# A change to a kernel

A Trainium2 kernel in raw Bass. Each change is traced through the code before it is run; then its result is given, and at the end why.

## The inputs

From the reference program:

~~~python
kernel_name = 'mk_sandwich_d1_jaxref_r8_21e0ab'
~~~

The reference program's inputs, by name, type and shape:

~~~text
L0_attn_x: float32 [4, 1024, 128]
L0_attn_Wq: float32 [128, 128]
L0_attn_bq: float32 [128]
L0_attn_Wk: float32 [128, 128]
L0_attn_bk: float32 [128]
L0_attn_Wv: float32 [128, 128]
L0_attn_bv: float32 [128]
L0_attn_Wo: float32 [128, 128]
L0_attn_bo: float32 [128]
L0_ffn_Wq: float32 [128, 128]
L0_ffn_bq: float32 [128]
L0_ffn_Wk: float32 [128, 128]
L0_ffn_bk: float32 [128]
L0_ffn_Wv: float32 [128, 128]
L0_ffn_bv: float32 [128]
L0_ffn_Wo: float32 [128, 128]
L0_ffn_bo: float32 [128]
L0_ffn_ln1_g: float32 [128]
L0_ffn_ln1_b: float32 [128]
L0_ffn_ln2_g: float32 [128]
L0_ffn_ln2_b: float32 [128]
L0_ffn_gate_w: float32 [128, 8]
L0_ffn_gate_b: float32 [8]
L0_ffn_W1: float32 [8, 128, 512]
L0_ffn_b1: float32 [8, 512]
L0_ffn_W2: float32 [8, 512, 128]
L0_ffn_b2: float32 [8, 128]
~~~

## The kernel

This version passes the check below. Parts that the changes do not touch are left out, as marked.

~~~python
from contextlib import ExitStack
import concourse.bass as bass
from concourse import mybir
F32 = mybir.dt.float32
F32R = mybir.dt.float32r
BF16 = mybir.dt.bfloat16
ALU = mybir.AluOpType
ACT = mybir.ActivationFunctionType
AX = mybir.AxisListType
P = 128
D = 128
B, T = 4, 1024
# ... lines 13 to 15 left out
GH = 4
G = H // GH
S = B * G
HW = P // GH
SCALE = DH ** -0.5
EPS = 1e-5
E, FF = 8, 512
FT = FF // P
HALF = 512
HQ = HALF // P
BIG = -1.0e30
ROW_BIAS = 3 * DH
ROW_MAX = 3 * DH + 2
def slopes():
# ... lines 30 to 38 stand in the diff
        self.chunks = []
        for qt in range(TB):
            for kh in range(2):
# ... lines 42 to 50 stand in the diff
                self.quads.append((qh, kt))
        self.diagonals = [t for t, (qh, kt) in enumerate(self.quads) if causal and kt * P >= qh * HALF]
        self.na = len(self.chunks)
        self.nq = len(self.quads)
        self.nb = GH * self.nq
        self.half_end = [max(i for i, q in enumerate(self.quads) if q[0] == h) for h in range(2)]
        nq = self.nq
# ... lines 58 to 69 left out
        for i in range(nq):
            first, last = (0, a_steps) if i < a_steps else (a_steps, nq)
# ... lines 72 to 76 left out
    def interleave(self, bs, ass):
        out = []
        nb, na = len(bs), len(ass)
        for i in range(nb):
            out += ass[na * i // nb:na * (i + 1) // nb]
            out.append(bs[i])
        return out if nb else list(ass)
    def body(self, do_proj=True, do_a1=True, do_a2=True):
        out = []
        for i in range(self.nq):
            q = i + self.lead
# ... lines 88 to 94 stand in the diff
                if at == i and do_proj:
                    out.append(("proj", 3, n))
            if i in self.o_steps:
# ... lines 98 to 108 stand in the diff
        return {step: place for place, step in enumerate(order)}
    def prologue(self):
        out = [("proj", 0, n) for n in range(4)]
        ahead = [("proj", s, n) for s in (1, 2) for n in range(4)]
        early = 5 if self.causal else 8
        out += self.interleave(ahead[:early], [("a", 0, c) for c in range(self.na)])
        out += [("m", 0, 0), ("mtr", 0, 0), ("mtr", 0, 1)]
        bs = [("b", 0, i) for i in range(GH * self.lead)]
        out += self.interleave(bs[:GH] + ahead[early:], [("a", 1, c) for c in range(self.a_next)])
        out += bs[GH:] + [("pv", 0, 0)]
# ... lines 119 to 126 stand in the diff
    def __mul__(self, k):
        if k not in self.kept:
            self.kept[k] = self.eng.snap(self.value * k)
        return self.kept[k]
# ... lines 131 to 137 left out
class Slot:
# ... lines 139 to 144 left out
    def count(self, per, more=0):
        return self.batch * (G * per) + (self.g * per + more)
def three(pe, out, a, b, start=True, stop=True):
    pe.matmul(out, a[0], b[0], start=start, stop=False)
# ... lines 149 to 155 stand in the diff
        def sb(name, shape, dt=F32):
            return ctx.enter_context(nc.sbuf_tensor(f"{tag}_{name}", shape, dt))
        def sem(name):
# ... lines 159 to 172 stand in the diff
        mhi = sb("mhi", [P, TB, GH], F32R)
        mpad = sb("mpad", [P, TB, P])
        osb = sb("osb", [P, 2, HALF])
        rec = sb("rec", [P, HQ, GH])
        a_bank = [bank(f"a{i}") for i in range(A_BANKS)]
# ... lines 178 to 180 left out
        in_prologue = plan.places(plan.prologue())
        assert len(in_body) % A_BANKS == 0
        proj_made = sem("proj_made")
        proj_read = sem("proj_read")
        split_done = sem("split_done")
# ... lines 186 to 192 stand in the diff
        m_step = sem("m_step")
        m_padded = sem("m_padded")
        m_turned = sem("m_turned")
        fqm_made = sem("fqm_made")
        b_made = sem("b_made")
# ... lines 198 to 205 left out
        def done(eng, semaphore, per, s, i):
            eng.wait_ge(semaphore, (s + 1).count(per, i + 1))
        block = ctx.enter_context(nc.Block())
        def run(eng, emit):
            emit(plan.prologue(), Slot(0, 0), 0, 0, in_prologue, [])
            with eng.Fori(0, B - 1) as batch:
                b = Register(eng, batch)
                for g in range(G):
                    emit(plan.body(), Slot(b, g), b, g, in_body, plan.body())
            before = plan.body()
            for g in range(G):
                s = (B - 1) * G + g
                steps = plan.body(s + 3 < S, s + 1 < S, s + 2 < S)
                emit(steps, Slot(B - 1, g), B - 1, g, in_body, before)
                before = steps
        def where(b, g, ds):
            return (b + (g + ds) // G, (g + ds) % G)
        @block.tensor
        def _(pe):
            for semaphore, per in ((proj_made, 4), (a_made, NA), (m_turned, 2), (b_made, NB),
                                   (pv_done, NQ), (o_turned, 2)):
                pe.sem_inc(semaphore, per)
            def emit(steps, s0, b0, g0, places, before):
# ... lines 229 to 231 left out
                def bank_free(step):
                    place = places[step] - A_BANKS
                    while True:
# ... lines 235 to 237 left out
                        what, ds, n = held[place]
# ... lines 239 to 250 left out
                for what, ds, n in steps:
                    s = s0 + ds
                    if what in RING:
                        bank_free((what, ds, n))
                        misc = a_bank[places[what, ds, n] % A_BANKS]
                    if what == "proj":
                        b, g = where(b0, g0, ds)
                        m, h = 1 - n % 2, n // 2
                        x = [part[:, bass.ds(b * T + h * HALF, HALF)] for part in xT]
                        alibi = causal and m == 1
                        mm = three(pe, misc[:, :], [part[:, m, g, :] for part in w3], x, stop=not alibi)
                        if alibi:
                            mm = pe.matmul(misc[:, :], slope_rows[:, g, :],
# ... lines 264 to 278 stand in the diff
                            pe.wait_ge(init, 4)
                        done(pe, m_padded, 1, s, 0)
                        for i in range(HQ):
                            mm = pe.transpose(misc[:, i * P:(i + 1) * P], mpad[:, n * HQ + i, :], ident[:, :])
# ... lines 283 to 289 stand in the diff
                        back, k = last_user(NB, n, B_BANKS)
                        done(pe, exp_done, NB, s - back, k)
                        q0 = max(qh * HALF, kt * P) if causal else qh * HALF
# ... lines 293 to 299 stand in the diff
                        _, g = where(b0, g0, ds)
                        qh, kt = plan.quads[n]
                        if n == 0:
                            done(pe, v_staged, 1, s, 0)
                        if n == 0 or plan.quads[n - 1][0] != qh:
# ... lines 305 to 310 left out
                        for j in range(GH):
                            mm = pe.matmul(pv_bank[HW * j:HW * (j + 1), HALF - w:HALF],
                                           vst[g % 2][:, kt, j, :], probs[n % PROBS][:, j, 0:w],
                                           start=(kt == 0), stop=(n == plan.half_end[qh]))
                        mm.then_inc(pv_done, 1)
                    elif what == "otr":
                        done(pe, o_read, 2, s, n)
                        for i in range(HQ):
                            mm = pe.transpose(misc[:, i * P:(i + 1) * P], osb[:, n, i * P:(i + 1) * P],
                                              ident[:, :])
                        mm.then_inc(o_turned, 1)
# ... lines 322 to 327 left out
        def _(act):
            for semaphore, per in ((proj_read, 4), (exp_done, NB), (o_read, 2)):
                act.sem_inc(semaphore, per)
            def emit(steps, s0, b0, g0, places, before):
                for what, ds, n in steps:
                    s = s0 + ds
                    if what == "proj":
                        _, g = where(b0, g0, ds)
                        m = 1 - n % 2
                        done(act, proj_made, 4, s, n)
                        done(act, split_done, 4, s, n - 2)
                        misc = a_bank[places[what, ds, n] % A_BANKS]
                        act.activation(u[n % 2][:, :], misc[:, :], ACT.Identity,
# ... lines 341 to 347 stand in the diff
                        done(act, b_made, NB, s, n)
                        if n % GH == 0:
                            done(act, pv_done, NQ, s, t - PROBS)
                        act.activation(probs[t % PROBS][:, j, 0:w], b_bank[n % B_BANKS][:, 0:w],
                                       ACT.Exp).then_inc(exp_done, 1)
                    elif what == "oev":
                        done(act, pv_done, NQ, s, plan.half_end[n])
                        done(act, o_turned, 2, s - 1, n)
                        act.activation(osb[:, n, :], pv_bank[:, :], ACT.Identity).then_inc(o_read, 1)
            run(act, emit)
        @block.vector
        def _(dve):
            for semaphore, per in ((a_read, NA), (m_padded, 1), (fqm_made, 2), (o_done, 2),
                                   (m_step, 2), (o_step, 2)):
                dve.sem_inc(semaphore, per)
            def emit(steps, s0, b0, g0, places, before):
                for what, ds, n in steps:
                    s = s0 + ds
                    b, g = where(b0, g0, ds)
                    if what == "proj" and ds == 0:
                        m, h = 1 - n % 2, n // 2
                        half = slice(h * HALF, (h + 1) * HALF)
                        un = u[n % 2]
                        own = 4 * h + 2 * (n % 2)
                        done(dve, proj_read, 4, s, n)
                        done(dve, split_done, 4, s, n - 1)
                        dve.tensor_copy(hi[:, :], un[:, :]).then_inc(dve_step, 1)
                        dve.wait_ge(dve_step, own + 1)
                        dve.tensor_tensor(part[:, :], hi[:, :].bitcast(F32),
# ... lines 377 to 402 stand in the diff
                        done(dve, m_padded, 1, s - 1, 0)
                        done(dve, m_turned, 2, s - 1, 1)
                        dve.tensor_tensor(mfull[:, :, :], mx[:, 0, :, :], mx[:, 1, :, :],
# ... lines 406 to 413 left out
                    elif what == "mtr":
                        done(dve, m_turned, 2, s, n)
                        misc = a_bank[places[what, ds, n] % A_BANKS]
                        h = slice(n * HALF, (n + 1) * HALF)
                        dve.tensor_tensor(fqm[g % 2][:, h], fq[g][:, h].bitcast(F32), misc[:, :],
                                          ALU.add).then_inc(fqm_made, 1)
                    elif what == "otr":
                        misc = a_bank[places[what, ds, n] % A_BANKS]
# ... lines 422 to 434 left out
        def _(pool):
            for semaphore, per in ((split_done, 4), (v_staged, 1), (masked, len(plan.diagonals))):
                if per:
                    pool.sem_inc(semaphore, per)
            pool.memset(mpad[:, :, :], 0.0).then_inc(init, 1)
            pool.memset(mx[:, :, :, :], -3.0e38).then_inc(init, 1)
# ... lines 441 to 447 left out
            pool.sem_inc(pool_step, count - 2 + count)
            def await_(semaphore, per, s, i):
                done(pool, semaphore, per, s, i)
                pool.sem_inc(pool_passed, 1)
            def stage_values(b, g):
                src = values[:, bass.ds(b * TB, TB), g * GH * DH:(g + 1) * GH * DH]
                pool.tensor_copy(vst[g % 2][:, :, :, 0:DH],
                                 src.rearrange("p t (j c) -> p t j c", j=GH)).then_inc(v_staged, 1)
            def emit(steps, s0, b0, g0, places, before):
                if steps[0][1] == 0 and steps[0][0] == "proj":
                    stage_values(0, 0)
                else:
                    if any(k[0] == "pv" and k[1] == 1 for k in steps):
                        b, g = where(b0, g0, 1)
                        await_(pv_done, NQ, s0 - 1, NQ - 1)
                        stage_values(b, g)
                first = True
                for what, ds, n in steps:
                    s = s0 + ds
                    if what == "b" and n % GH == GH - 1 and n // GH in plan.diagonals:
                        await_(exp_done, NB, s, n)
# ... lines 469 to 475 left out
                    if ds == 3 and first:
                        await_(b_made, NB, s - 4, NB - 1)
                        first = False
                    if places is in_prologue and ds == 0:
                        continue
                    un = u[n % 2]
                    await_(proj_read, 4, s, n)
                    await_(split_done, 4, s, n - 1)
                    step = 4 * h + 2 * (n % 2)
                    half = slice(h * HALF, (h + 1) * HALF)
                    pool.tensor_tensor(hi[:, :], un[:, :], split_sign[:, 2:3].broadcast_to([P, HALF]),
                                       ALU.add).then_inc(pool_step, 1)
                    await_(pool_step, count, s, step)
                    pool.tensor_tensor(part[:, :], hi[:, :].bitcast(F32),
# ... lines 490 to 498 stand in the diff
    "act": {"heads_t": .24, "root1": 1.2, "norm1": 1.5},
    "dve": {"y": .7, "stats1": .85, "scale1": 1.25},
    "pool": {"x1": 1.87},
}
ONLY_SPLIT = {
# ... lines 504 to 508 left out
SPLIT_OFF = {
# ... lines 510 to 514 left out
def rows_pass(nc, tag, heads, x, turned, values, wo, bo, wv, bv, eps, zero, ident, kept=None, kept_u=None, extra=None):
    extra = extra or {}
    with ExitStack() as ctx:
        def sb(name, shape, dt=F32):
            return ctx.enter_context(nc.sbuf_tensor(f"{tag}_{name}", shape, dt))
        def sem(name):
            return ctx.enter_context(nc.semaphore(f"{tag}_{name}"))
        def banks(name):
            return [ctx.enter_context(nc.psum_tensor(f"{tag}_bank_{name}{i}", [P, HQ, P], F32)) for i in range(2)]
# ... lines 524 to 546 left out
        def order(who):
            steps = dict(SPLIT_OFF[who], **JOIN[who]) if join else ONLY_SPLIT[who]
# ... lines 549 to 557 left out
        block = ctx.enter_context(nc.Block())
        @block.sync
        def _(sp):
            extra.get("sync", lambda _: None)(sp)
            if join:
                for n in range(2):
                    sp.dma_start(x_in[n][:, :, :], group(x, n)).then_inc(x_landed[n], 16)
                for n in range(GROUPS):
                    after(sp, "pool", "x1", n)
                    sp.dma_start(group(kept, n), joined[n % 4][:, :, :]).then_inc(kept_landed[n % 4], 16)
                    if n + 2 < GROUPS:
                        sp.dma_start(x_in[n % 2][:, :, :], group(x, n + 2)).then_inc(x_landed[n % 2], 16)
                    after(sp, "act", "norm2", n)
                    sp.dma_start(group(kept_u, n), normed[n % 4][:, :, :]).then_inc(kept_u_landed[n % 4], 16)
                for s in kept_landed + kept_u_landed:
                    sp.wait_ge(s, 16 * GROUPS // 4)
        @block.tensor
        def _(pe):
            extra.get("tensor", lambda _: None)(pe)
            for step, n in order("pe"):
                i = n % 2
                if step == "turn_heads":
                    after(pe, "act", "heads_t", n - 2)
                    for t in range(HQ):
                        mm = pe.transpose(h_bank[i][:, t, :], heads[:, n * HQ + t, :], ident[:, :])
                elif step == "project":
                    after(pe, "act", "heads_t", n)
                    after(pe, "dve", "y", n - 2)
                    for t in range(HQ):
                        mm = pe.matmul(y_bank[i][:, t, :], heads_t[i][:, t * P:(t + 1) * P], wo[:, :],
                                       start=True, stop=True)
                elif step == "turn":
                    after(pe, "act", "norm2", n)
                    after(pe, "act", "turned", n - 2)
                    for t in range(HQ):
                        mm = pe.transpose(n_bank[i][:, t, :], normed[n % 4][:, t, :], ident[:, :])
                elif step == "values":
                    after(pe, "act", "turned", n)
                    after(pe, "dve", "values", n - 2)
                    for t in range(HQ):
                        mm = pe.matmul(v_bank[i][:, t, :], turned32[i][:, t * P:(t + 1) * P], wv[:, :],
                                       start=True, stop=True)
                mm.then_inc(made["pe", step], 1)
                if step == "values":
                    extra.get("tensor_between", lambda *_: None)(pe, n)
# ... lines 603 to 687 left out
        def _(pool):
            extra.get("gpsimd", lambda _: None)(pool)
            for step, n in order("pool"):
                if step == "x1":
                    after(pool, "act", "norm1", n)
                    after(pool, "act", "norm2", n - 4)
                    after(pool, "dve", "stats2", n - 4)
                    pool.wait_ge(x_landed[n % 2], 16 * (n // 2 + 1))
                    if n >= 4:
                        pool.wait_ge(kept_landed[n % 4], 16 * (n // 4))
                    pool.tensor_tensor(joined[n % 4][:, :, :], x_in[n % 2][:, :, :], z[n % 2][:, :, :],
                                       ALU.add).then_inc(made["pool", step], 1)
                else:
                    after(pool, "act", "turned", n)
                    pool.tensor_tensor(turned[0][:, n * HALF:(n + 1) * HALF], turned32[n % 2][:, :],
                                       zero.broadcast_to([P, HALF]), ALU.add).then_inc(made["pool", step], 1)
# ... lines 704 to 711 left out
    def count(self, per, more=0):
# ... lines 713 to 716 left out
ENTER = {
# ... lines 718 to 727 left out
LEAVE = {
# ... lines 729 to 737 left out
HIDDEN = {
# ... lines 739 to 750 left out
OUTPUT = {
# ... lines 752 to 755 left out
def tail(nc, heads, kept_u, kept, out_v, wo, rows, gate_w, ident, rank, pows, b1t, b2, W1, W2):
    with ExitStack() as ctx:
        def sb(name, shape, dt=F32):
            return ctx.enter_context(nc.sbuf_tensor(f"t_{name}", shape, dt))
        def sem(name):
            return ctx.enter_context(nc.semaphore(f"t_{name}"))
        def bank(name):
            return ctx.enter_context(nc.psum_tensor(f"t_bank_{name}", [P, HALF], F32))
# ... lines 764 to 807 left out
        steps = {id(enter): ENTER, id(leave): LEAVE, id(hidden): HIDDEN, id(output): OUTPUT}
        in_sems = [[sem(f"{n}_landed{i}") for i in range(2)] for n in ("heads", "u", "x")]
# ... lines 810 to 816 left out
        dve_passed = sem("dve_passed")
# ... lines 818 to 837 left out
        def run(eng, who, emit):
            def part(windows, now):
                for name, step, d in order(who, windows):
                    emit(name, step, now + d)
            part((-1,), Turn(0, -1))
            part((-1, 0), Turn(0, 0))
            with eng.Fori(0, (NBLK - 2) // 2) as register:
                pair = Register(eng, register)
                for c in (1, 2):
                    part((-1, 0, 1), Turn(pair, c))
            part((0, 1), Turn(0, NBLK - 1))
            part((1,), Turn(0, NBLK))
# ... lines 850 to 855 left out
        block = ctx.enter_context(nc.Block())
        @block.sync
        def _(sp):
            def load(turn, register, c):
                at = bass.ds(register * (2 * HQ) + c * HQ, HQ)
                i = turn.side
                after(sp, enter, "pe", "turn_heads", turn - 2)
                sp.dma_start(heads_in[i][:, :, :], heads[:, at, :]).then_inc(in_sems[0][i], 16)
                after(sp, enter, "pool", "w", turn - 2)
                sp.dma_start(u_in[i][:, :, :], kept_u[:, at, :]).then_inc(in_sems[1][i], 16)
            def load_x(turn, register, c):
                after(sp, leave, "pool", "out", turn - 2)
                sp.dma_start(x_in[turn.side][:, :, :],
                             kept[:, bass.ds(register * (2 * HQ) + c * HQ, HQ), :]).then_inc(in_sems[2][turn.side], 16)
            def store(turn, register, c):
                after(sp, leave, "pool", "out", turn)
                sp.dma_start(out_v[:, bass.ds(register * (2 * HQ) + c * HQ, HQ), :],
                             z_out[turn.side][:, :, :]).then_inc(stored[turn.side], 16)
            load(Turn(0, 0), 0, 0)
            load(Turn(0, 1), 0, 1)
            load_x(Turn(0, 0), 0, 0)
            for e in range(E):
                if e >= 2:
                    sp.wait_ge(w_lo_made, 2 * (e - 1))
                sp.dma_start(raw[0][e % 2][:, :], W1[e]).then_inc(raw_in[e % 2], 16)
                sp.dma_start(raw[1][e % 2][:, :].rearrange("p (t d) -> p t d", t=FT),
                             W2[e].rearrange("(t p) d -> p t d", p=P)).then_inc(raw_in[e % 2], 16)
            with sp.Fori(0, (NBLK - 2) // 2) as register:
                pair = Register(sp, register)
                for c in (1, 2):
                    load(Turn(pair, c + 1), register, c + 1)
                    load_x(Turn(pair, c), register, c)
                    store(Turn(pair, c - 1), register, c - 1)
            load_x(Turn(0, NBLK - 1), 0, NBLK - 1)
            store(Turn(0, NBLK - 2), 0, NBLK - 2)
            store(Turn(0, NBLK - 1), 0, NBLK - 1)
            for s in stored:
                sp.wait_ge(s, 16 * NBLK // 2)
# ... lines 894 to 1017 left out
        def _(dve):
# ... lines 1019 to 1043 left out
            def emit(stage, step, turn):
# ... lines 1045 to 1086 left out
                elif (stage, step) == ("enter", "top0"):
                    pick(0)
                    then("chosen0", dve.tensor_copy(chosen[:, :, :], key[:, :, :]))
                    dve.scalar_tensor_tensor(rest[:, :, :], key[:, :, :], -4.0, rest[:, :, :],
                                             ALU.mult, ALU.add).then_inc(enter["dve"], 1)
# ... lines 1092 to 1139 left out
                elif stage == "output":
# ... lines 1141 to 1144 left out
                    dve.tensor_tensor(acc[i][:, :], acc[i][:, :], weighed[:, :],
                                      ALU.add).then_inc(output["dve"], 1)
            run(dve, "dve", emit)
        @block.gpsimd
        def _(pool):
# ... lines 1150 to 1153 left out
            def passed(*what):
                after(pool, *what)
                pool.sem_inc(pool_passed, 1)
# ... lines 1157 to 1162 left out
            def emit(stage, step, turn):
# ... lines 1164 to 1174 left out
                elif (stage, step) == ("enter", "w"):
# ... lines 1176 to 1179 left out
                    pool.sem_inc(pool_passed, 1)
# ... lines 1181 to 1202 left out
                elif (stage, step) == ("leave", "out"):
                    passed(leave, "dve", "centre2", turn)
                    pool.wait_ge(in_sems[2][i], turn.landed())
                    pool.sem_inc(pool_passed, 1)
                    if not (type(turn.pair) is int and turn.c < 2):
                        pool.wait_ge(stored[i], (turn - 2).landed())
                        pool.sem_inc(pool_passed, 1)
                    binary(z_out[i][:, :, :], z[:, :, :], x_in[i][:, :, :], ALU.add, leave)
                elif stage == "hidden":
                    f, e = int(step[2]), int(step[4:])
                    before, p = (turn, e - 2) if e >= 2 else (turn - 1, E + e - 2)
# ... lines 1214 to 1218 left out
def build(nc, x, w, consts, out):
    with ExitStack() as ctx:
        def sb(name, shape, dt=F32):
            return ctx.enter_context(nc.sbuf_tensor(name, shape, dt))
        def sem(name):
            return ctx.enter_context(nc.semaphore(name))
# ... lines 1225 to 1229 left out
        ident = sb("ident", [P, P])
# ... lines 1231 to 1235 left out
        early = ExitStack()
        def sb_early(name, shape, dt=F32):
            return early.enter_context(nc.sbuf_tensor(name, shape, dt))
        turned = [sb_early(f"turned_{k}", [P, NT * P], F32R) for k in ("hi", "lo")]
        split_sign = sb_early("split_sign", [P, 3])
# ... lines 1241 to 1247 stand in the diff
        wo = [sb_early("wo0", [P, D]), wo1]
        bv = [sb_early(f"bv{i}", [P, D]) for i in range(2)]
        bo0 = sb_early("bo0", [P, D])
        sides = ("L0_attn_", "L0_ffn_")
        with ExitStack() as c2:
            raw = [[c2.enter_context(nc.sbuf_tensor(f"raw{i}{m}", [P, D], F32)) for m in range(2)] for i in range(2)]
            raw_b = c2.enter_context(nc.sbuf_tensor("raw_b", [1, 2, 2, D], F32))
            row3 = c2.enter_context(nc.sbuf_tensor("row3", [1, 2, 2, G, P], F32))
            cols = c2.enter_context(nc.psum_tensor("cols", [P, 2 * 2 * G], F32))
            pads_landed = c2.enter_context(nc.semaphore("pads_landed"))
            others_landed = c2.enter_context(nc.semaphore("others_landed"))
            x_first = c2.enter_context(nc.sbuf_tensor("x_first", [P, NT, D], F32))
# ... lines 1260 to 1270 stand in the diff
                return w[name].rearrange("(a d) -> a d", a=1).broadcast_to([P, n])
            first = [(pow_cols[:, :], consts["pow_cols"]), (ident[:, :], consts["ident"]),
                     (wv[0][:, :], w["L0_attn_Wv"]), (bv[0][:, :], across("L0_attn_bv"))]
            pads = [(raw[i][m][:, :], w[sides[i] + n]) for i in range(2) for m, n in ((0, "Wq"), (1, "Wk"))]
# ... lines 1275 to 1281 stand in the diff
                      (split_sign[:, :], consts["split_sign"]),
                      (rank[:, :], consts["rank"])]
            others += [(t[:, :], across("L0_ffn_" + n)) for n, t in ln_rows.items()]
            def sync(sp):
# ... lines 1286 to 1288 left out
                for dst, src in pads[0::2]:
                    sp.dma_start(dst, src).then_inc(pads_landed, 16)
                for dst, src in others:
                    sp.dma_start(dst, src).then_inc(others_landed, 16)
                sp.wait_ge(others_landed, 16 * len(others))
            def scalar(act):
                for dst, src in first:
                    act.dma_start(dst, src).then_inc(first_landed, 16)
                for dst, src in pads[1::2]:
                    act.dma_start(dst, src).then_inc(pads_landed, 16)
                act.wait_ge(first_landed, 16 * len(first))
            def tensor(pe):
                pe.wait_ge(first_landed, 16 * len(first))
            def vector(dve):
                dve.wait_ge(first_landed, 16 * len(first))
            def gpsimd(pool):
# ... lines 1305 to 1310 stand in the diff
                for i in range(2):
                    for m in range(2):
                        row = row3[0:1, i, m, :, :].rearrange("p g (j r) -> p (g j) r", j=GH)
# ... lines 1314 to 1322 left out
                for i in range(2):
                    for m in range(2):
                        dst = w3_32[i][:, m, :, :].rearrange("p g (j r) -> p (g j) r", j=GH)
                        for k in range(3):
                            pool.tensor_copy(dst[:, :, k * DH:(k + 1) * DH],
                                             raw[i][m][:, :].rearrange("p (h d) -> p h d", h=H)).then_inc(padded, 1)
                for i in range(2):
                    pool.wait_ge(padded, 6 * (i + 1))
# ... lines 1331 to 1339 stand in the diff
                    dve.wait_ge(padded_hi, i + 1)
                    dve.tensor_tensor(w3[i][1][:, :, :, :], w3_32[i][:, :, :, :],
                                      w3[i][0][:, :, :, :].bitcast(F32), ALU.subtract)
            def tensor_between(pe, n):
# ... lines 1344 to 1348 left out
                for i, m, g in columns[(n - 2) * 3:(n - 1) * 3]:
                    c = (i * 2 + m) * G + g
                    mm = pe.matmul(cols[:, c:c + 1], row3[0:1, i, m, g, :], ones_row[0:1, 0:1],
                                   start=True, stop=True)
                    if c == len(columns) - 1:
                        mm.then_inc(turned_in, 1)
# ... lines 1355 to 1358 left out
                    op = act.activation(bias2[i][:, :, :], v[:, i, :, :], ACT.Identity)
                op.then_inc(turned_in, 1)
            extra = dict(sync=sync, scalar=scalar, tensor=tensor, vector=vector, gpsimd=gpsimd,
                         tensor_between=tensor_between, vector_end=vector_end, scalar_end=scalar_end, x_landed=x_landed)
# ... lines 1363 to 1373 stand in the diff
        b1t = sb("b1t", [P, FT, E])
        gate_row = sb("gate_row", [P, E])
        select = sb("select", [E, E, P])
        with ExitStack() as c2:
            b1 = c2.enter_context(nc.sbuf_tensor("b1", [E, FF], F32))
            cols = c2.enter_context(nc.psum_tensor("b1cols", [P, FT, E], F32))
            got = c2.enter_context(nc.semaphore("moe_got"))
            tr = c2.enter_context(nc.semaphore("moe_tr"))
            block = c2.enter_context(nc.Block())
# ... lines 1383 to 1386 left out
            def _(sp):
                for dst, src in wanted:
                    sp.dma_start(dst, src).then_inc(got, 16)
            @block.tensor
            def _(pe):
                pe.wait_ge(got, 16 * len(wanted))
                for f in range(FT):
                    mm = pe.transpose(cols[:, f, :], b1[:, f * P:(f + 1) * P], ident[0:E, 0:E])
                mm.then_inc(tr, 1)
            @block.vector
            def _(dve):
                dve.wait_ge(tr, 1)
                dve.tensor_copy(b1t[:, :, :], cols[:, :, :]).then_inc(tr, 1)
        rows = dict(ln_rows, bo=bo1, gate_b=gate_row, select=select[:, :, :])
# ... lines 1401 to 1408 left out
def shape_constants():
    import numpy as np
    lane = np.arange(P)
# ... lines 1412 to 1417 left out
    for _ in range(3):
        part = (rest.view(np.uint32) & np.uint32(0xFFFF0000)).view(np.float32)
# ... lines 1420 to 1423 left out
    return {
        "ident": np.eye(P, dtype=np.float32),
        "split_sign": -np.stack([query_lo, key_lo, 0 * lane], 1).astype(np.float32),
        "rank": np.tile(np.arange(E, 0, -1, dtype=np.float32), (P, 1)),
        "ones_row": np.ones((1, P), np.float32),
        "pow_cols": np.tile(np.array([EPS, -0.5, np.e, 0.0], np.float32), (P, 1)),
# ... lines 1430 to 1436 stand in the diff
    import concourse.bacc as bacc
    from concourse.bass_utils import run_bass_kernel_spmd
    nc = bacc.Bacc("TRN2", target_bir_lowering=False, num_devices=1)
# ... lines 1440 to 1445 left out
    for name, a in arrays.items():
        aps[name] = nc.dram_tensor(name, a.shape, mybir.dt.from_np(a.dtype), kind="ExternalInput").ap()
    out = nc.dram_tensor("out_0", (B, T, D), F32, kind="ExternalOutput").ap()
    consts = {k[6:]: v for k, v in aps.items() if k.startswith("const_")}
# ... lines 1450 to 1452 left out
~~~

## The check

Each version is built for the chip and then run in the instruction-level simulator with its race detector on. The run must end, and the outputs must be finite and agree with the reference within bounds. A version can fail by a data race, a semaphore race, a deadlock, NaN or inf, wrong values, a read of memory that it has not written, or a refusal by the build. The simulator fills memory that was never written with NaN and refuses most reads of bytes that still belong to an earlier tile.

## Change 1, to the kernel above

~~~diff
--- before.py
+++ after.py
@@ -30,9 +30,11 @@
     start = 2.0 ** (-(2.0 ** (3 - 4)))
     return [start * start ** i for i in range(H)]
 RING = ("a", "proj", "otr", "mtr")
-A_BANKS = 4
-B_BANKS = 3
+A_BANKS = 3
+B_BANKS = 4
 PROBS = 4
+KEYS = 16 * GH
+PAIR = 2 * HW
 class Plan:
     def __init__(self, causal):
         self.causal = causal
@@ -42,9 +44,9 @@
                 n = min(HALF, (qt + 1) * P - kh * HALF) if causal else HALF
                 if n <= 0:
                     continue
-                for j in range(GH):
-                    self.chunks.append((qt, kh, j, n))
-        self.ragged = [i for i, (qt, kh, j, n) in enumerate(self.chunks) if causal and kh * HALF + n == (qt + 1) * P]
+                per = 2 if n <= HALF // 2 else 1
+                for j in (0, 2) if per == 2 else (0, 2, 1, 3):
+                    self.chunks.append((qt, kh, list(range(j, j + per)), n))
         self.quads = []
         for qh in range(2):
             for kt in range((qh + 1) * HQ if causal else TB):
@@ -88,7 +90,14 @@
             ds, q = (0, q) if q < self.nq else (1, q - self.nq)
             bs = [("b", ds, q * GH + j) for j in range(GH)] if ds == 0 or do_a1 else []
             ass = [("a", d, c) for d, c in self.a_of_step[i] if (do_a1 if d == 1 else do_a2)]
-            out += self.interleave(bs, ass)
+            early = len(ass) // 2
+            out += bs + ass[:early]
+            dp, p = (0, i + 1) if i + 1 < self.nq else (1, 0)
+            if dp == 0 or do_a1:
+                out.append(("pv", dp, p))
+                if p in self.half_end:
+                    out.append(("oev", dp, self.half_end.index(p)))
+            out += ass[early:]
             if i == self.m_step and do_a1:
                 out.append(("m", 1, 0))
             for n, at in enumerate(self.proj_steps):
@@ -98,11 +107,6 @@
                 out.append(("otr", 0, self.o_steps.index(i)))
             if i in self.mt_steps and do_a1:
                 out.append(("mtr", 1, self.mt_steps.index(i)))
-            dp, p = (0, i + 1) if i + 1 < self.nq else (1, 0)
-            if dp == 0 or do_a1:
-                out.append(("pv", dp, p))
-                if p in self.half_end:
-                    out.append(("oev", dp, self.half_end.index(p)))
         return out
     def places(self, steps):
         order = [step for step in steps if step[0] in RING]
@@ -119,8 +123,6 @@
         return out
 def last_user(n, i, banks):
     return (0, i - banks) if i >= banks else (1, max(k for k in range(n) if k % banks == i))
-def b_head(n):
-    return (n + 2) % GH
 class Register:
     def __init__(self, eng, value):
         self.eng, self.value, self.kept = eng, value, {}
@@ -149,7 +151,7 @@
     pe.matmul(out, a[0], b[1], start=False, stop=False)
     return pe.matmul(out, a[1], b[0], start=False, stop=stop)
 def attention(nc, tag, plan, xT, values, heads_out, w3, bias2, slope_rows, iota_rows, split_sign,
-              ident, causal_rows):
+              ident, half_ident, half_mask, km):
     causal = plan.causal
     NA, NB, NQ = plan.na, plan.nb, plan.nq
     with ExitStack() as ctx:
@@ -159,14 +161,13 @@
             return ctx.enter_context(nc.semaphore(f"{tag}_{name}"))
         def bank(name):
             return ctx.enter_context(nc.psum_tensor(f"{tag}_{name}", [P, HALF], F32))
-        fk = [sb(f"fk{i}", [P, T], F32R) for i in range(4)]
         fq = [sb(f"fq{i}", [P, T], F32R) for i in range(4)]
         fqm = [sb(f"fqm{i}", [P, T], F32R) for i in range(2)]
         u = [sb(f"u{i}", [P, HALF]) for i in range(2)]
         hi = sb("hi", [P, HALF], F32R)
         part = sb("part", [P, HALF])
         probs = [sb(f"probs{i}", [P, GH, HALF]) for i in range(PROBS)]
-        scrap = [sb(f"scrap{i}", [P, HALF]) for i in range(2)]
+        fk = [sb(f"fk{i}", [P, HALF], F32R) for i in range(2)]
         vst = [sb(f"vst{i}", [P, TB, GH, HW]) for i in range(2)]
         mx = sb("mx", [P, 2, TB, GH])
         mfull = sb("mfull", [P, TB, GH])
@@ -186,7 +187,7 @@
         pool_step = sem("pool_step")
         pool_passed = sem("pool_passed")
         dve_step = sem("dve_step")
-        dve_passed = sem("dve_passed")
+        keys_spread = [sem(f"keys_spread{i}") for i in range(2)]
         v_staged = sem("v_staged")
         a_made = sem("a_made")
         a_read = sem("a_read")
@@ -264,15 +265,24 @@
                                            iota_rows[:, h * HALF:(h + 1) * HALF], start=False, stop=True)
                         mm.then_inc(proj_made, 1)
                     elif what == "a":
-                        qt, kh, j, w = plan.chunks[n]
+                        qt, kh, heads, w = plan.chunks[n]
                         _, g = where(b0, g0, ds)
-                        needs = [max(2 * kh, 2 * (qt // HQ) + 1) for qt, kh, _, _ in plan.chunks[:n + 1]]
-                        if n == 0 or needs[-1] > max(needs[:-1]):
-                            done(pe, split_done, 4, s, needs[-1])
-                        rows = slice(HW * j, HW * (j + 1))
-                        mm = pe.matmul(misc[:, 0:w], fq[g][rows, qt * P:(qt + 1) * P],
-                                       fk[g][rows, kh * HALF:kh * HALF + w],
-                                       start=True, stop=True)
+                        if (qt // HQ, kh) not in [(qt // HQ, kh) for qt, kh, _, _ in plan.chunks[:n]]:
+                            done(pe, split_done, 4, s, 2 * (qt // HQ) + 1)
+                            done(pe, keys_spread[kh], KEYS, s, KEYS - 1)
+                        diagonal = causal and kh * HALF + w == (qt + 1) * P
+                        k = len(heads)
+                        scores = misc[:, 0:k * w].rearrange("p (k w) -> p k w", k=k)
+                        rows = slice(PAIR * (heads[0] // 2), PAIR * (heads[0] // 2 + 1))
+                        first = heads[0] % 2
+                        mm = pe.matmul(scores, fq[g][rows, qt * P:(qt + 1) * P],
+                                       km[g][rows, first:first + k, kh * HALF:kh * HALF + w],
+                                       start=True, stop=not diagonal)
+                        if diagonal:
+                            for i in range(2):
+                                mm = pe.matmul(scores[:, :, w - P:w], half_ident[rows, i, :],
+                                               half_mask[rows, i, None, :].broadcast_to([PAIR, k, P]),
+                                               start=False, stop=(i == 1))
                         mm.then_inc(a_made, 1)
                     elif what == "mtr":
                         if prologue and ds == 0 and n == 0:
@@ -283,7 +293,7 @@
                         mm.then_inc(m_turned, 1)
                     elif what == "b":
                         _, g = where(b0, g0, ds)
-                        t, j = n // GH, b_head(n)
+                        t, j = n // GH, n % GH
                         qh, kt = plan.quads[t]
                         if n == 0 or plan.quads[(n - 1) // GH][0] != qh:
                             done(pe, fqm_made, 2, s, qh)
@@ -293,7 +303,7 @@
                         w = (qh + 1) * HALF - q0
                         out = b_bank[n % B_BANKS]
                         rows = slice(HW * j, HW * (j + 1))
-                        mm = pe.matmul(out[:, 0:w], fk[g][rows, kt * P:(kt + 1) * P],
+                        mm = pe.matmul(out[:, 0:w], km[g][rows, j % 2, kt * P:(kt + 1) * P],
                                        fqm[g % 2][rows, q0:q0 + w], start=True, stop=True)
                         mm.then_inc(b_made, 1)
                     elif what == "pv":
@@ -341,7 +351,7 @@
                                        scale=1.0 if m else SCALE,
                                        bias=bias2[:, m, g:g + 1]).then_inc(proj_read, 1)
                     elif what == "b":
-                        t, j = n // GH, b_head(n)
+                        t, j = n // GH, n % GH
                         qh, kt = plan.quads[t]
                         q0 = max(qh * HALF, kt * P) if causal else qh * HALF
                         w = (qh + 1) * HALF - q0
@@ -377,26 +387,20 @@
                                           split_sign[:, m:m + 1].broadcast_to([P, HALF]),
                                           ALU.mult).then_inc(dve_step, 1)
                         dve.wait_ge(dve_step, own + 2)
-                        dst = fk if m else fq
-                        dve.tensor_tensor(dst[g][:, half], part[:, :], un[:, :], ALU.add).then_inc(split_done, 1)
+                        dst = fk[h][:, :] if m else fq[g][:, half]
+                        dve.tensor_tensor(dst, part[:, :], un[:, :], ALU.add).then_inc(split_done, 1)
                     elif what == "a":
-                        qt, kh, j, w = plan.chunks[n]
+                        qt, kh, heads, w = plan.chunks[n]
                         done(dve, a_made, NA, s, n)
                         if n == 0:
                             if places is in_prologue and ds == 0:
                                 dve.wait_ge(init, 4)
                             done(dve, m_step, 2, s - 1, 0)
-                        scores = a_bank[places[what, ds, n] % A_BANKS][:, 0:w]
-                        if n in plan.ragged:
-                            ragged = plan.ragged.index(n)
-                            if ragged >= 2:
-                                done(dve, a_read, NA, s, plan.ragged[ragged - 2])
-                            dve.sem_inc(dve_passed, 1)
-                            dve.tensor_tensor_reduce(scrap[ragged % 2][:, 0:w], scores, causal_rows[:, HALF - w:HALF], 1.0,
-                                                     -3.0e38, ALU.add, ALU.max,
-                                                     mx[:, kh, qt, j:j + 1]).then_inc(a_read, 1)
-                        else:
-                            dve.tensor_reduce(mx[:, kh, qt, j:j + 1], scores, AX.X, ALU.max).then_inc(a_read, 1)
+                        k = len(heads)
+                        scores = a_bank[places[what, ds, n] % A_BANKS]
+                        dve.tensor_reduce(mx[:, kh, qt, heads[0]:heads[0] + k],
+                                          scores[:, 0:k * w].rearrange("p (k w) -> p k w", k=k),
+                                          AX.X, ALU.max).then_inc(a_read, 1)
                     elif what == "m":
                         done(dve, a_read, NA, s, NA - 1)
                         done(dve, m_step, 2, s - 1, 1)
@@ -490,9 +494,29 @@
                                        split_sign[:, m:m + 1].broadcast_to([P, HALF]),
                                        ALU.mult).then_inc(pool_step, 1)
                     await_(pool_step, count, s, step + 1)
-                    dst = fk if m else fq
-                    pool.tensor_tensor(dst[g][:, half], part[:, :], un[:, :], ALU.add).then_inc(split_done, 1)
+                    if m:
+                        await_(keys_spread[h], KEYS, s - 1, KEYS - 1)
+                    dst = fk[h][:, :] if m else fq[g][:, half]
+                    pool.tensor_tensor(dst, part[:, :], un[:, :], ALU.add).then_inc(split_done, 1)
             run(pool, emit)
+        @block.sync
+        def _(sp):
+            for semaphore in keys_spread:
+                sp.sem_inc(semaphore, KEYS)
+            def emit(steps, s0, b0, g0, places, before):
+                for what, ds, n in steps:
+                    if what != "proj" or n % 2:
+                        continue
+                    s, h = s0 + ds, n // 2
+                    _, g = where(b0, g0, ds)
+                    if ds == 3 and n == 0:
+                        done(sp, b_made, NB, s - 4, NB - 1)
+                    done(sp, split_done, 4, s, n)
+                    for j in range(GH):
+                        rows = slice(HW * j, HW * (j + 1))
+                        sp.dma_start(km[g][rows, j % 2, h * HALF:(h + 1) * HALF].bitcast(F32),
+                                     fk[h][rows, :].bitcast(F32)).then_inc(keys_spread[h], 16)
+            run(sp, emit)
 GROUPS = NT // HQ
 JOIN = {
     "pe": {"turn_heads": 0, "project": .4},
@@ -1241,7 +1265,9 @@
         ones_row = sb_early("ones_row", [1, P])
         slope_rows = sb_early("slope_rows", [6, G, P], BF16)
         iota_rows = sb_early("iota_rows", [6, T], BF16)
-        causal_rows = sb_early("causal_rows", [P, HALF])
+        half_ident = sb_early("half_ident", [P, 2, P], BF16)
+        half_mask = sb_early("half_mask", [P, 2, P], BF16)
+        km = [sb_early(f"km{i}", [P, 2, T], F32R) for i in range(4)]
         w3 = [[sb_early(f"w3_{k}{i}", [P, 2, G, P], F32R) for k in ("hi", "lo")] for i in range(2)]
         bias2 = [sb_early(f"bias2_{i}", [P, 2, G]) for i in range(2)]
         wv = [sb_early(f"wv{i}", [P, D]) for i in range(2)]
@@ -1260,11 +1286,13 @@
             w3_32 = [c2.enter_context(nc.sbuf_tensor(f"w3_32_{i}", [P, 2, G, P], F32)) for i in range(2)]
             padded = c2.enter_context(nc.semaphore("padded"))
             padded_hi = c2.enter_context(nc.semaphore("padded_hi"))
+            cleared = c2.enter_context(nc.semaphore("cleared"))
             zeroed = c2.enter_context(nc.semaphore("zeroed"))
             spread = c2.enter_context(nc.semaphore("spread"))
             turned_in = c2.enter_context(nc.semaphore("turned_in"))
             x_landed = [c2.enter_context(nc.semaphore(f"x_landed{b}")) for b in range(B)]
             first_landed = c2.enter_context(nc.semaphore("first_landed"))
+            f32_mask = c2.enter_context(nc.sbuf_tensor("f32_mask", [P, 2, 2, P], F32))
             f32_slopes = c2.enter_context(nc.sbuf_tensor("f32_slopes", [6, G, P], F32))
             f32_iota = c2.enter_context(nc.sbuf_tensor("f32_iota", [6, T], F32))
             def across(name, n=D):
@@ -1275,7 +1303,7 @@
             pads += [(raw_b[0:1, i, m, :], w[sides[i] + n].rearrange("(a d) -> a d", a=1))
                      for i in range(2) for m, n in ((0, "bq"), (1, "bk"))]
             pads += [(f32_slopes[:, :, :], consts["slope_rows"]), (f32_iota[:, :], consts["iota_rows"]),
-                     (causal_rows[:, HALF - P:HALF], consts["causal"]), (ones_row[:, :], consts["ones_row"])]
+                     (f32_mask[:, :, :, :], consts["half_causal"]), (ones_row[:, :], consts["ones_row"])]
             others = [(wv[1][:, :], w["L0_ffn_Wv"]), (bv[1][:, :], across("L0_ffn_bv")),
                       (wo[0][:, :], w["L0_attn_Wo"]), (bo0[:, :], across("L0_attn_bo")),
                       (wo[1][:, :], w["L0_ffn_Wo"]), (bo1[:, :], across("L0_ffn_bo")),
@@ -1305,6 +1333,8 @@
                 for i in range(2):
                     pool.memset(w3_32[i][:, :, :, :], 0.0)
                 pool.memset(row3[:, :, :, :, :], 0.0).then_inc(zeroed, 1)
+                for i in range(2):
+                    pool.memset(km[i][:, :, :].bitcast(F32), 0.0).then_inc(cleared, 1)
                 pool.wait_ge(zeroed, 1)
                 pool.wait_ge(pads_landed, 16 * len(pads))
                 pool.wait_ge(first_landed, 16 * len(first))
@@ -1331,9 +1361,13 @@
                     pool.tensor_tensor(w3[i][0][:, :, :, :], w3_32[i][:, :, :, :],
                                        pow_cols[:, 3:4, None, None].broadcast_to([P, 2, G, P]),
                                        ALU.add).then_inc(padded_hi, 1)
+                for i in range(2, 4):
+                    pool.memset(km[i][:, :, :].bitcast(F32), 0.0).then_inc(cleared, 1)
+                pool.wait_ge(cleared, 4)
             def vector_end(dve):
                 dve.wait_ge(pads_landed, 16 * len(pads))
-                dve.memset(causal_rows[:, 0:HALF - P], 0.0)
+                dve.tensor_copy(half_ident[:, :, :], f32_mask[:, 0, :, :])
+                dve.tensor_copy(half_mask[:, :, :], f32_mask[:, 1, :, :])
                 dve.tensor_copy(slope_rows[:, :, :], f32_slopes[:, :, :])
                 dve.tensor_copy(iota_rows[:, :], f32_iota[:, :])
                 for i in range(2):
@@ -1363,11 +1397,11 @@
             rows_pass(nc, "first", None, x_first, turned, tokens, None, None, wv[0], bv[0], pow_cols[:, 0:1],
                       pow_cols[:, 3:4], ident, extra=extra)
         attention(nc, "at1", Plan(True), turned, tokens, tokens, w3[0], bias2[0], slope_rows, iota_rows,
-                  split_sign, ident, causal_rows)
+                  split_sign, ident, half_ident, half_mask, km)
         rows_pass(nc, "second", tokens, x_v, turned, tokens, wo[0], bo0, wv[1], bv[1], pow_cols[:, 0:1],
                   pow_cols[:, 3:4], ident, kept, kept_u)
         attention(nc, "at2", Plan(False), turned, tokens, tokens, w3[1], bias2[1], slope_rows, iota_rows,
-                  split_sign, ident, causal_rows)
+                  split_sign, ident, half_ident, half_mask, km)
         early.close()
         gate_w = sb("gate_w", [P, E])
         b2 = sb("b2", [E, D])
@@ -1430,7 +1464,10 @@
         "select": np.repeat(np.eye(E, dtype=np.float32)[:, :, None], P, 2),
         "iota_rows": np.repeat(np.stack([np.arange(T) % 256, np.arange(T) // 256]), 3, 0).astype(np.float32),
         "slope_rows": np.concatenate([parts, 256 * parts]),
-        "causal": np.where(lane[None, :] > lane[:, None], np.float32(BIG), np.float32(0)).astype(np.float32),
+        "half_causal": np.stack([np.stack([np.eye(P, dtype=np.float32)[i * PAIR:(i + 1) * PAIR] for i in range(2)], 1),
+                                 np.stack([np.where(lane[None, :] > lane[i * PAIR:(i + 1) * PAIR, None], np.float32(BIG),
+                                                    np.float32(0)).astype(np.float32) for i in range(2)], 1)],
+                                1)[np.arange(P) % PAIR],
     }
 def kernel(**inputs):
     import numpy as np
~~~

### Trace

1. Inventory of the diff.
- Constants: `A_BANKS` 4 to 3, `B_BANKS` 3 to 4, `KEYS` = 64, `PAIR` = 64.
- `Plan`: chunks carry a head list; `ragged` goes.
- `body`: `pv`/`oev` move between the two halves of the "a" steps.
- `b_head` goes; `n % GH` replaces it.
- Attention: four `fk` [P, T] become two [P, HALF]; `scrap` and `dve_passed` go; two `keys_spread` semaphores come.
- PE "a": 64-row matmul on `km`, plus two BF16 mask matmuls. PE "b": reads `km`.
- DVE: splits write `fk[h]`; "a" is a plain reduction to `mx`.
- Pool: new wait on `keys_spread`. SP: new stream of DMAs `fk` to `km`.
- Build: `km` ×4, `half_ident`, `half_mask`, `f32_mask`, `cleared`, new constant `half_causal`.

2. Banks. PSUM count: 3 + 4 + the PV bank, as 4 + 3 + 1 before. Does `assert len(in_body) % A_BANKS == 0` hold? Causal widths are 128, 256, 384, 512 for qt 0..3: 2+2+4+4 = 12 chunks. For qt 4..7: 4+2, 4+2, 4+4, 4+4 = 28. NA = 40. With 4 proj, 2 otr and 2 mtr that is 48, divisible by 3. Non-causal: 16 pairs × 4 = 64, plus 8 = 72, also divisible. Paired chunks have n ≤ 256, so k*w ≤ 512 and one bank holds the output. The `for j in (0, 2) if ... else ...` line parses as one conditional expression.

3. Order in `body`. Could `pv` now outrun its inputs? Step i emits the b's for quad i+lead first, then `pv` i+1, so with lead ≥ 1 the b's still come first. The lead is in left-out lines, but `bs` preceded `pv` before too, and nothing except a's, m, proj, otr and mtr was crossed. `pv` needs `exp_done`, `masked`, `v_staged` (at n == 0) and `oev` of the last half, none made from those crossed steps of the same step, except `oev` waiting `o_turned` for s-1. Causal half ends are 3 and 11, so the oevs lie at i = 2 and 10. An `otr` of the same slot must follow its `oev`, as `done(pe, o_read, 2, s, n)` demands; moving `oev` earlier only eases it. The `otr` of s-1 belongs to the previous body. No cycle appears.

4. Are the key planes right? SP copies rows 32j..32j+31 of `fk[h]` to `km[g][rows, j % 2, h half]`. For heads 2 and 3, rows are 64:128; plane 0 holds head 2 in rows 64:96 and plane 1 holds head 3 in rows 96:128. A 64-row contraction with `fq` rows 64:128 gives head 2 from plane 0 and head 3 from plane 1, provided the other 32 rows are zero. Who writes those? `pool.memset(km[i]...)` for i 0,1 then 2,3, each on `cleared`, with `pool.wait_ge(cleared, 4)` before the first block ends. SP never writes the complementary planes, so they stay zero in both layers. For single chunks, `first:first+1` picks the same plane. The "b" matmul uses 32 rows and plane j % 2, which is the head's data.

5. `keys_spread` arithmetic. Per slot and half: four DMAs × 16 = 64. The head start by `sp.sem_inc(semaphore, KEYS)` is 64. PE at s=0 waits (0+1)*64 + 64 = 128: start plus slot 0, all four. At s=5: 448 = 64 + 6*64. At s=15: 1088. All full totals. Can slot s+1 fill the count of slot s? Its DMAs wait `split_done` of s+1, which Pool makes only after `await_(keys_spread[h], KEYS, s - 1, KEYS - 1)`. For s=1 that is 128, slot 0 finished. So no intermediate value is ambiguous.

6. A doubt: the Trainium skill, in its DMA page, says a DMA semaphore should be dedicated and 0 at its first DMA use, and waited on in multiples of 16. Here it stands at 64 first. All increments come from the SP stream and the waits are multiples of 16. The printed code has no refusal for it, and the arithmetic of step 5 needs nothing from a zero start. It remains a risk, not a finding.

7. `fk[h]` and `km` hazards. Read after write: `done(sp, split_done, 4, s, n)` with n = 0 or 2 is the key split (m = 1 - n%2 = 1), so half h has landed before the DMA. The wait counts both DVE's slot-0 and Pool's later increments, serialised by the `split_done` n-1 waits. Write after read on `fk[h]`: Pool's wait above; DVE writes slot 0 only. Write after read on `km[g]`: slot s shares g with s-4; SP waits the last `b_made` of s-4 at ds==3, n==0. PE's a's of s-4 come earlier in program order, and the skill states that matmuls complete in program order. In the first attention's prologue slots 0..2 use fresh buffers. For s=3 the wait is (s-4+1)=0 slots plus NB, met by the head start.

8. PE reads. First use of each (qt//4, kh) waits `split_done` 2*(qt//4)+1, the query half, and the whole spread of kh. Causal: (0,0) at chunk 0; (1,0) at qt 4; (1,1) next. For (1,0) keys half 0 is already spread. The b's of a slot follow its a's, through m and mtr, so both halves are covered. Both halves of the last slot are waited by PE, so no DMA outlives the block.

9. Deadlock by the new chain? Pool s waits SP s-1; SP s-1 waits splits s-1 and `b_made` s-5; PE's a of slot s comes at ds 1 or 2 in the body while proj is ds 3. In the prologue, proj of slot 0 precedes everything and DVE makes its splits without Pool. A three-back bank wait reaches only earlier PE steps, whose consumers depend on earlier steps still. Closed.

10. Mask. `half_causal` has shape [64, 2, 2, 128], indexed by `arange(P) % 64` into [128, 2, 2, 128], matching `f32_mask`. Axis 1 = 0 is identity, 1 is mask; the i axis chooses identity rows 64i..64i+63. The sum over i gives mask[q, k] = BIG for k > q. It lands on the last 128 columns of each head, the diagonal block. The copies in `vector_end` wait `16 * len(pads)`, with `f32_mask` in `pads`. The wide matmul has start=True and the masks start=False on columns it wrote, so they add. The stop on a subset has no hardware effect by the skill. The operands pair BF16 with BF16, with 64 rows and equal base partitions.

11. Row tiles. Two TensorE writes from different row tiles of one tiling mode into one bank and quadrant at once would collide. The mask matmuls use the same `rows` as the score matmul. Successive a's go to different banks, and reuse waits for the reader. The b's with four banks put head j in bank j; PE waits for exp before reuse. No collision.

12. Reduction: input [P, k, w] in PSUM, output `mx[:, kh, qt, heads[0]:+k]`, [P, k]; all four heads are covered for either chunk form. Only one PSUM input. Unwritten kh=1 entries keep the -3.0e38 fill.

13. DMA legality. Both sides are bitcast to F32, so no cast is asked of HWDGE, which cannot cast. Partition is dim 0, inner runs are 512 contiguous words. `km` is written as F32 and read as F32R; the bits come from F32R results and zeros, so the values are those the old `fk` had. Whether a builder check on producers of F32R operands objects is not shown.

14. Space. `km` adds 32 KiB; `causal_rows`, old `fk` and `scrap` give back 2, 12 and 4. Attention totals about 85 KiB of its own, plus about 105 KiB visible early data, below 208 KiB. The first rows pass has hidden buffers, so its total cannot be formed; visible parts leave a wide margin.

15. Weighing. No race, cycle or wrong index was found. The riskiest new access is the DMA overwrite of `km[g]`, closed by `done(sp, b_made, NB, s - 4, NB - 1)`, with the overwrite of `fk[h]` closed by Pool's `keys_spread` wait. The residual risks are the pre-raised DMA semaphore and the F32 writes under an F32R matmul. The forecast is a pass.

Verdict before the run: it passes the check (chance of passing: 80 in 100).

### Result

The version passed the check. It also gave the right result on a Trainium2 chip.

## Why change 1 passed

A near version failed with a semaphore race:

~~~text
SemaphoreRace: PE (I-575) waits for semaphore $133 at1_keys_spread >= 192, which can be met by SP (I-10884) (incremented it to 128), SP (I-10886) (incremented it to 144), SP (I-10887) (incremented it to 160), SP (I-10888) (incremented it to 176), SP (I-10889) (incremented it to 192) and also by SP (I-10884) (incremented it to 128), SP (I-10887) (incremented it to 160), SP (I-10888) (incremented it to 176), SP (I-10889) (incremented it to 192), SP (I-10891) (incremented it to 208): on hardware the wait may pass after either.
~~~

From that version to this one:

~~~diff
--- before.py
+++ after.py
@@ -188,5 +188,5 @@
         pool_passed = sem("pool_passed")
         dve_step = sem("dve_step")
-        keys_spread = sem("keys_spread")
+        keys_spread = [sem(f"keys_spread{i}") for i in range(2)]
         v_staged = sem("v_staged")
         a_made = sem("a_made")
@@ -270,5 +270,5 @@
                         if (qt // HQ, kh) not in [(qt // HQ, kh) for qt, kh, _, _ in plan.chunks[:n]]:
                             done(pe, split_done, 4, s, 2 * (qt // HQ) + 1)
-                            done(pe, keys_spread, 2 * KEYS, s, KEYS * (kh + 1) - 1)
+                            done(pe, keys_spread[kh], KEYS, s, KEYS - 1)
                         diagonal = causal and kh * HALF + w == (qt + 1) * P
                         k = len(heads)
@@ -496,5 +496,5 @@
                     await_(pool_step, count, s, step + 1)
                     if m:
-                        await_(keys_spread, 2 * KEYS, s - 1, KEYS * (h + 1) - 1)
+                        await_(keys_spread[h], KEYS, s - 1, KEYS - 1)
                     dst = fk[h][:, :] if m else fq[g][:, half]
                     pool.tensor_tensor(dst, part[:, :], un[:, :], ALU.add).then_inc(split_done, 1)
@@ -502,5 +502,6 @@
         @block.sync
         def _(sp):
-            sp.sem_inc(keys_spread, 2 * KEYS)
+            for semaphore in keys_spread:
+                sp.sem_inc(semaphore, KEYS)
             def emit(steps, s0, b0, g0, places, before):
                 for what, ds, n in steps:
@@ -515,5 +516,5 @@
                         rows = slice(HW * j, HW * (j + 1))
                         sp.dma_start(km[g][rows, j % 2, h * HALF:(h + 1) * HALF].bitcast(F32),
-                                     fk[h][rows, :].bitcast(F32)).then_inc(keys_spread, 16)
+                                     fk[h][rows, :].bitcast(F32)).then_inc(keys_spread[h], 16)
             run(sp, emit)
 GROUPS = NT // HQ
~~~

The easiest place to break is PE's read of `km` after SP's copies. SP issues four DMAs for key half 0, then four for half 1. The second group waits only for `split_done`, not for the first group to land. The Trainium skill's DMA page says completion is not FIFO per issuing engine, and that two in-flight DMAs sharing a semaphore can fill each other's count.

The near version had one `keys_spread`, raised to 128 first. PE's wait for 192 could be met by I-10886, I-10887, I-10888 and I-10889. It could also be met without I-10886, by I-10887, I-10888, I-10889 and I-10891. I-10891 is likely the first half-1 copy. PE could then read `km` rows not yet copied.

Here `.then_inc(keys_spread[h], 16)` and `done(pe, keys_spread[kh], KEYS, s, KEYS - 1)` keep the halves apart. For slot 0 the start is 64 and four copies make 128, exactly the wait.

The next slot cannot fill that count. Its split of the same half follows `await_(keys_spread[h], KEYS, s - 1, KEYS - 1)`, and SP's copies wait for that split. Each wait thus needs every copy of its group. The rule comes from the message and the DMA page.

The trace in hindsight. The forecast was right. Step 5 decided it: it counts four copies per slot and half, obtains 128, 448 and 1088, and closes the overlap with the next slot by Pool's wait. It takes the separation of the halves from the array of semaphores and does not spell out that a shared one would mix them.



The result settles two open doubts for this kernel: the semaphore raised to 64 before its first DMA (step 6), and the F32 writes under an F32R matmul (step 13). The build, the simulator and the chip run all accepted both. Step 2's PV bank, step 3's lead and part of step 14's space estimate rested on left-out lines.

To carry over. When a change adds groups of DMAs that can be in flight together, check for each wait that no copy of a later group can raise the same semaphore before the awaited group has fully landed, even when one queue issues them all.
